# A change to a kernel

A Trainium2 kernel in raw Bass. Each change is traced through the code before it is run; then its result is given, and at the end why.

## The inputs

From the reference program:

~~~python
kernel_name = 'mk_vit_tower_d1_tok_img768_r4_7be031'
~~~

The reference program's inputs, by name, type and shape:

~~~text
x: float32 [8, 3, 128, 128]
L0_tok_W: float32 [192, 768]
L0_tok_b: float32 [192]
L0_attn_wq: float32 [192, 192]
L0_attn_bq: float32 [192]
L0_attn_wk: float32 [192, 192]
L0_attn_bk: float32 [192]
L0_attn_wv: float32 [192, 192]
L0_attn_bv: float32 [192]
L0_attn_wo: float32 [192, 192]
L0_attn_bo: float32 [192]
L0_ffn_phi: float32 [192, 32, 32]
L0_ffn_scale: float32 [1]
L0_ffn_w1: float32 [32, 192, 768]
L0_ffn_b1: float32 [32, 768]
L0_ffn_w2: float32 [32, 768, 192]
L0_ffn_b2: float32 [32, 192]
~~~

## The kernel

This version passes the check below. Parts that the changes do not touch are left out, as marked.

~~~python
import concourse.bass as bass
from concourse import mybir
from contextlib import ExitStack
F32 = mybir.dt.float32
F32R = mybir.dt.float32r
ALU = mybir.AluOpType
ACT = mybir.ActivationFunctionType
AX = mybir.AxisListType
P = 128
B, L, D = 8, 64, 192
DC = D - P
NT = B * L // P
PK = 6
E, S, H = 32, 32, 768
HT = H // P
ROWS = S * B
EG = 4
NG = E // EG
GC = EG * S
EO_IN = 2 * 16
LN_EPS = 1e-5
L2_EPS2 = 1e-24
WARM_UP = 10
SB = S // 2
D1 = D + 1
DC1 = DC + 1
KC, QC, VC, OC = 0, D1, 2 * D1, 3 * D1
PT = E * S // P
W1 = H + H // 2
W2 = HT * D
C_PAIRS = ((0, 2), (1, 4), (3, 5))
BANK_FIRST = (0, 2, 4)
ALL, OWN, REST = slice(0, EG * S), slice(0, S), slice(S, EG * S)
FIRST_SLOTS = (((1, ALL), (0, OWN), (2, OWN), (3, OWN)), ((0, REST), (2, REST), (3, REST)))
MORE = len(FIRST_SLOTS[1])
def vit_block(nc, xT, wtokT, tokbias, wattnA, wattnC, phi, scale, b2, wts, out):
    out_v = out.rearrange("b l d -> (b l) d").rearrange("(t p) d -> p t d", p=P)
    ctx = ExitStack()
    with ctx:
        def sb(name, shape, dt=F32):
            return ctx.enter_context(nc.sbuf_tensor(name, shape, dt))
        def sem(name):
            return ctx.enter_context(nc.semaphore(name))
        raw = sb("raw", [P, EG, W1 + W2 + HT])
        w1h = sb("w1h", [P, 2, W1], F32R)
        w1l = sb("w1l", [P, 2, W1], F32R)
        w2s = sb("w2s", [P, 2, HT, 2 * D], F32R)
        xABh = sb("xABh", [P, EG, ROWS], F32R)
        xABl = sb("xABl", [P, EG, ROWS], F32R)
        xCh = sb("xCh", [P, EG, ROWS], F32R)
        xCl = sb("xCl", [P, EG, ROWS], F32R)
        hf = sb("hf", [P, 2 * HT * ROWS])
        hh = sb("hh", [P, 2, HT, ROWS], F32R)
        hl = sb("hl", [P, 2, HT, ROWS], F32R)
        eol = sb("eol", [P, 2, D])
        eot = sb("eot", [P, 2, D])
        eog = sb("eog", [P, B, D])
        cws = sb("cws", [P, NT, GC])
        cwT = sb("cwT", [P, NT * P])
        dwn = sb("dwn", [P, NT, GC])
        pe_exp = sb("pe_exp", [P, NT, E * S])
        gate = sb("gate", [P, NT, E])
        gexp = sb("gexp", [P, NT, E])
        gateT = sb("gateT", [E, NT * P])
        xnp = sb("xnp", [P, NT, D + DC])
        ident = sb("ident", [P, P])
# ... lines 67 to 79 left out
        b2s = sb("b2s", [E, D])
# ... lines 81 to 95 left out
        sE = sb("sE", [P, NT, E])
        rE = sb("rE", [P, NT, E])
# ... lines 98 to 105 left out
        phCs = hl[:, 0, 0:4, :].rearrange("p t r -> p (t r)")
        prob = cws
        probT = cwT
        R = ctx.enter_context(nc.psum_tensor("R", [P, 4, 512], F32))
        EO = ctx.enter_context(nc.psum_tensor("EO", [P, 2, 512], F32))
        Y = ctx.enter_context(nc.psum_tensor("Y", [P, 2, 512], F32))
        G = 3
        wtok_in, bias_in, attn_in, phi_in, scl_in, b2_in = (
            sem(n) for n in ("wtok_in", "bias_in", "attn_in", "phi_in", "scl_in", "b2_in"))
        tok_in = [sem(f"tok_in{t}") for t in range(NT)]
        w1_in = [sem(f"w1_in{s}") for s in range(EG)]
        w2_in = [sem(f"w2_in{s}") for s in range(EG)]
        eo_in = [sem(f"eo_in{s}") for s in range(EG)]
# ... lines 119 to 127 left out
            sem(n) for n in ("phsq_up", "phss_up", "pinv_up", "phs_up", "phin_up", "phT_mm", "phh_up", "phl_up", "xnh_up"))
        lg_mm, lgm_up, lge_up, nM_up, tE_up, rE_up, gate_up, gT_mm, gT_up = (
            sem(n) for n in ("lg_mm", "lgm_up", "lge_up", "nM_up", "tE_up", "rE_up", "gate_up", "gT_mm", "gT_up"))
        rest_up, rE1_up = sem("rest_up"), sem("rE1_up")
        link_s = sem("dve_link")
        w1_hi, w1_lo, w2_hi, w2_lo = (sem(n) for n in ("w1_hi", "w1_lo", "w2_hi", "w2_lo"))
        pair_mm = sem("pair_mm")
        f1_bank, gelu_bank, h_hi, h_hi1, h_lo = (sem(n) for n in ("f1_bank", "gelu_bank", "h_hi", "h_hi1", "h_lo"))
        f2_bank, eo_cp, eo_add = (sem(n) for n in ("f2_bank", "eo_cp", "eo_add"))
        cws_up, cwT_mm, cwT_up, comb = (sem(n) for n in ("cws_up", "cwT_mm", "cwT_up", "comb"))
        dwn_up, half_comb = sem("dwn_up"), sem("half_comb")
        sl_mm, sl_hi, sl_lo = (sem(n) for n in ("sl_mm", "sl_hi", "sl_lo"))
        block = ctx.enter_context(nc.Block())
        def wait(eng, s, value):
            if not isinstance(value, int) or value > 0:
                eng.wait_ge(s, value)
        def groups(eng, body):
            body(0, True, False)
            with eng.Fori(1, NG - 1) as j:
                body(j, False, False)
            body(NG - 1, False, True)
        def load(slot, e):
            nc.sync.dma_start(raw[:, slot, 0:W1], wts[bass.ds(e, 1), :, 0:W1]).then_inc(w1_in[slot], 16)
            nc.sync.dma_start(raw[:, slot, W1:], wts[bass.ds(e, 1), :, W1:]).then_inc(w2_in[slot], 16)
        def hidden(par, k):
            at = (par * HT + 2 * k) * ROWS
            return hf[:, at:at + 2 * ROWS].rearrange("p (t r) -> p t r", t=2)
        def slot_bank(q, first=False):
            bank = (R[:, G, :], R[:, 2, :], Y[:, 0, :], Y[:, 1, :])[q] if first else R[:, (G, 0, 1, 2)[q], :]
            return bank.rearrange("p (b n) -> p n b", b=4)
        def images(x, par):
            return x[:, :, :].rearrange("p e (s b) -> p (e s) b", b=B)[:, :, par::2]
        def v_bank(t):
            return EO[:, t % 2, D * (t // 2):D * (t // 2) + D]
        def logit_banks(t):
            return (Y[:, :, :], R[:, 0:2, :], Y[:, :, :], EO[:, :, :])[t]
# ... lines 164 to 168 left out
        def _(sp):
# ... lines 170 to 180 left out
            for e in range(EG):
                load(e, e)
            sp.dma_start(b2s[:, :], b2).then_inc(b2_in, 16)
            def body(j, first, last):
                for i in range(EG):
                    e = j * EG + i
                    for r in range(2):
                        sp.wait_ge(eo_add, e * 2 + (r + 1))
                        if i == 0 and r == 0:
                            wait(sp, comb, j)
                        at = S * i + SB * r
                        sp.dma_start(eog[at:at + SB, :, :], eot[:, r, :]).then_inc(eo_in[i], 16)
                    if not last:
                        sp.wait_ge(w1_lo, e + 1)
                        sp.wait_ge(w2_lo, e + 1)
                        sp.wait_ge(gelu_bank, e * 3 + 3)
                        load(i, e + EG)
            groups(sp, body)
            for t in range(2):
                sp.wait_ge(fin_up, t + 1)
                sp.dma_start(out_v[:, 2 * t:2 * t + 2, :], xn[:, 2 * t:2 * t + 2, :]).then_inc(out_done, 16)
            sp.wait_ge(out_done, 32)
        @block.gpsimd
        def _(pool):
# ... lines 205 to 223 left out
            def weights(dst, j, t, scales):
                return nc.gpsimd.tensor_tensor(
                    dst[:, t, :].rearrange("p (e s) -> p e s", s=S),
                    pe_exp[:, t, bass.ds(j * GC, GC)].rearrange("p (e s) -> p e s", s=S),
                    experts_of(scales, j, t), ALU.mult)
            def w1_first(e):
                pool.wait_ge(w1_hi, e + 1)
                nc.gpsimd.tensor_tensor(w1l[:, e, :], raw[:, e, 0:W1], w1h[:, e, :].bitcast(F32),
                                        ALU.subtract).then_inc(w1_lo, 1)
            def w2_first(_):
                pool.wait_ge(w2_hi, 1)
                nc.gpsimd.tensor_tensor(w2s[:, 0, :, D:2 * D], raw[:, 0, W1:W1 + W2].rearrange("p (t d) -> p t d", t=HT),
                                        w2s[:, 0, :, 0:D].bitcast(F32), ALU.subtract).then_inc(w2_lo, 1)
            def first_dwn(t):
                pool.wait_ge(rE_up, t + 1)
                weights(dwn, 0, t, rE).then_inc(dwn_up, 1)
            turns((w1_first, (34.2, 37.5,)), (w2_first, (19.7,)), (pow1, (11.0, 13.4, 16.1, 22.4,)),
                  (phi_pow, (17.5,)), (pow2, (25.5, 31.8, 36.9, 41.5,)), (first_dwn, (40.2, 48.1, 49.0, 50.6,)))
            def body(j, first, last):
                if first:
                    pool.wait_ge(rE1_up, 1)
                    pool.wait_ge(sl_mm, 4)
                    for t in range(NT):
                        weights(dwn, 1, t, rE).then_inc(dwn_up, 1)
                    pool.wait_ge(gate_up, 1)
                wait(pool, cwT_mm, j)
                for t in range(NT):
                    x = weights(cws, j, t, gexp)
                x.then_inc(cws_up, 1)
                if not (first or last):
                    pool.wait_ge(sl_mm, j * 4 + 4)
                    for t in range(NT):
                        weights(dwn, j + 1, t, rE).then_inc(dwn_up, 1)
            groups(pool, body)
        @block.scalar
        def _(act):
# ... lines 260 to 280 left out
            def w1_split(e, par, slot, grp):
                act.wait_ge(w1_in[slot], grp * 16 + 16)
                wait(act, f1_bank, (e - 2) * 3 + 3 if not isinstance(e, int) or e >= 2 else 0)
                nc.scalar.activation(w1h[:, par, :], raw[:, slot, 0:W1], ACT.Copy).then_inc(w1_hi, 1)
            def w2_split(e, par, slot, grp):
                act.wait_ge(w2_in[slot], grp * 16 + 16)
                wait(act, f2_bank, (e - 2) * 2 + 2 if not isinstance(e, int) or e >= 2 else 0)
                nc.scalar.activation(w2s[:, par, :, 0:D],
                                     raw[:, slot, W1:W1 + W2].rearrange("p (t d) -> p t d", t=HT),
                                     ACT.Copy).then_inc(w2_hi, 1)
            def gelu(n, par, slot, grp):
                act.wait_ge(w2_in[slot], grp * 16 + 16)
                wait(act, h_lo, (n - 2) * 3 + 3 if not isinstance(n, int) or n >= 2 else 0)
                for k in range(3):
                    act.wait_ge(f1_bank, n * 3 + (k + 1))
                    for m in range(2):
                        t = 2 * k + m
                        at = par * HT * ROWS + t * ROWS
                        g = nc.scalar.activation(hf[:, at:at + ROWS], R[:, k, m * ROWS:(m + 1) * ROWS], ACT.Gelu,
                                                 bias=raw[:, slot, W1 + W2 + t:W1 + W2 + t + 1])
                    g.then_inc(gelu_bank, 1)
                act.wait_ge(gelu_bank, n * 3 + 2)
                wait(act, f2_bank, (n - 2) * 2 + 2 if not isinstance(n, int) or n >= 2 else 0)
                nc.scalar.activation(hh[:, par, 2:4, :], hidden(par, 1), ACT.Copy).then_inc(h_hi1, 1)
            def slots_hi(jj):
                for q in range(4):
                    x = (xABh, xCh)[q // 2]
                    act.wait_ge(sl_mm, jj * 4 + (q + 1))
                    nc.scalar.activation(images(x, q % 2), slot_bank(q), ACT.Copy).then_inc(sl_hi, 1)
# ... lines 310 to 361 left out
            turns((fold_vo, (7.7,)), (phi_squares, (12.3, 14.9,)), (phi_scale, (19.6, 23.1,)),
# ... lines 363 to 366 left out
                  (logits_rest, (53.8,)), (expert_max, (39.6, 48.3, 48.8, 54.8,)),
                  (slots_hi_first, (52.5, 55.1,)), (gelu_table, (56.5,)),
                  (lambda _: w1_split(0, 0, 0, 0), (32.9,)), (lambda _: w1_split(1, 1, 1, 0), (34.4,)),
                  (lambda _: w2_split(0, 0, 0, 0), (18.4,)))
            gelu(0, 0, 0, 0)
            def body(j, first, last):
                for i in range(EG):
                    e = j * EG + i
                    more = not (last and i == EG - 1)
                    end = last and i == EG - 2
                    if not (last and i >= EG - 2):
                        w1_split(e + 2, i % 2, (i + 2) % EG, j + (i + 2) // EG)
                    if end:
                        w2_split(e + 1, (i + 1) % 2, (i + 1) % EG, j + (i + 1) // EG)
                    if more:
                        gelu(e + 1, (i + 1) % 2, (i + 1) % EG, j + (i + 1) // EG)
                    if more and i != 2:
                        w2_split(e + 1, (i + 1) % 2, (i + 1) % EG, j + (i + 1) // EG)
                    for r in range(2):
                        act.wait_ge(f2_bank, e * 2 + (r + 1))
                        wait(act, eo_add, e * 2 + (r - 1))
                        nc.scalar.activation(eol[:, r, :], EO[:, r, D:2 * D], ACT.Copy).then_inc(eo_cp, 1)
                        if r == 0:
                            if first and i == EG - 1:
                                act.wait_ge(gT_mm, 1)
                                nc.scalar.activation(gateT[:, :], Y[0:E, 0, :], ACT.Copy).then_inc(gT_up, 1)
                            if i == (EG - 1 if first else 1):
                                act.wait_ge(cwT_mm, j + 1)
                                wait(act, comb, j)
                                nc.scalar.activation(cwT[:, :], R[:, G, :], ACT.Copy).then_inc(cwT_up, 1)
                            if i == 2 and not last:
                                slots_hi(j + 1)
                                w2_split(e + 1, (i + 1) % 2, (i + 1) % EG, j + (i + 1) // EG)
            groups(act, body)
        @block.vector
        def _(dve):
            links = [0]
            def link(ins):
                links[0] += 1
                ins.then_inc(link_s, 1)
                dve.wait_ge(link_s, links[0])
            nc.vector.memset(xT2[DC:DC1, 1, :], 1.0).then_inc(ones_up, 1)
            def w1_split(e, par, slot, grp):
                dve.wait_ge(w1_hi, e + 1)
                nc.vector.tensor_tensor(w1l[:, par, :], raw[:, slot, 0:W1], w1h[:, par, :].bitcast(F32),
                                        ALU.subtract).then_inc(w1_lo, 1)
            def w2_split(e, par, slot, grp):
                dve.wait_ge(w2_hi, e + 1)
                nc.vector.tensor_tensor(w2s[:, par, :, D:2 * D],
                                        raw[:, slot, W1:W1 + W2].rearrange("p (t d) -> p t d", t=HT),
                                        w2s[:, par, :, 0:D].bitcast(F32), ALU.subtract).then_inc(w2_lo, 1)
            def h_split(n, par):
                wait(dve, f2_bank, (n - 2) * 2 + 2 if not isinstance(n, int) or n >= 2 else 0)
                def hi(k):
                    dve.wait_ge(gelu_bank, n * 3 + (k + 1))
                    nc.vector.tensor_copy(hh[:, par, 2 * k:2 * k + 2, :], hidden(par, k)).then_inc(h_hi, 1)
                def lo(k):
                    nc.vector.tensor_tensor(hl[:, par, 2 * k:2 * k + 2, :], hidden(par, k),
                                            hh[:, par, 2 * k:2 * k + 2, :].bitcast(F32), ALU.subtract).then_inc(h_lo, 1)
                hi(0)
                dve.wait_ge(h_hi, n * 2 + 1)
                lo(0)
                hi(2)
                dve.wait_ge(h_hi1, n + 1)
                lo(1)
                dve.wait_ge(h_hi, n * 2 + 2)
                lo(2)
            def slots_lo(jj):
                for q in range(4):
                    hi, lo = ((xABh, xABl), (xCh, xCl))[q // 2]
                    dve.wait_ge(sl_hi, jj * 4 + (q + 1) + MORE)
                    nc.vector.tensor_tensor(images(lo, q % 2), slot_bank(q), images(hi, q % 2).bitcast(F32),
                                            ALU.subtract).then_inc(sl_lo, 1)
            def slots_lo_first(part):
                for n, (q, cols) in enumerate(FIRST_SLOTS[part]):
                    hi, lo = ((xABh, xABl), (xCh, xCl))[q // 2]
                    dve.wait_ge(sl_hi, 4 * part + n + 1)
                    nc.vector.tensor_tensor(images(lo, q % 2)[:, cols, :], slot_bank(q, True)[:, cols, :],
                                            images(hi, q % 2)[:, cols, :].bitcast(F32), ALU.subtract).then_inc(sl_lo, 1)
# ... lines 446 to 506 left out
            def sum_of(t, a, b):
                link(nc.vector.tensor_reduce(sE[:, t, a:b], by_expert(pe_exp[:, t, :], a, b), AX.X, ALU.add))
                return nc.vector.reciprocal(rE[:, t, a:b], sE[:, t, a:b])
            def sums(t):
                dve.wait_ge(lge_up, t + 1)
                sum_of(t, 0, EG).then_inc(rE_up, 1)
            def sums_next(_):
                dve.wait_ge(lge_up, NT + 1)
                link(nc.vector.tensor_reduce(sE[:, :, EG:2 * EG],
                                             pe_exp[:, :, GC:2 * GC].rearrange("p t (e s) -> p t e s", s=S), AX.X, ALU.add))
                nc.vector.reciprocal(rE[:, :, EG:2 * EG], sE[:, :, EG:2 * EG]).then_inc(rE1_up, 1)
            def sums_rest(t):
                link(sum_of(t, 2 * EG, E))
            def fold_qk(_):
                dve.wait_ge(gqk_mm, 1)
                nc.vector.tensor_copy(gqk[:, 0, :], Y[:, 0, 0:D1])
                nc.vector.tensor_copy(gqk[0:DC1, 1, :], Y[0:DC1, 1, 0:D1]).then_inc(gqk_up, 1)
# ... lines 524 to 530 left out
            def phi_lo(part):
                for a in range(2):
# ... lines 533 to 537 left out
                    else:
                        nc.vector.tensor_tensor(phCs[DC:P, n], Y[0:DC, a, :], phCs[0:DC, n].bitcast(F32),
                                                ALU.subtract).then_inc(phl_up, 1)
            def xnT_lo(t):
                dve.wait_ge(xnh_up, t + 1)
                nc.vector.tensor_tensor(xABl[:, t, :], R[:, t, 2 * P:4 * P], xABh[:, t, :].bitcast(F32),
                                        ALU.subtract).then_inc(xnT_up, 1)
            def gates(_):
                dve.wait_ge(tE_up, NT)
                link(nc.vector.tensor_tensor(uE[:, :, :], sE[:, :, :], tE[:, :, :], ALU.mult))
                link(nc.vector.tensor_reduce(uS[:, :], uE[:, :, :], AX.X, ALU.add))
                link(nc.vector.reciprocal(ru[:, :], uS[:, :]))
                rub = ru[:, :].unsqueeze(2).broadcast_to([P, NT, E])
                nc.vector.tensor_tensor(gate[:, :, :], uE[:, :, :], rub, ALU.mult)
                nc.vector.tensor_tensor(gexp[:, :, :], tE[:, :, :], rub, ALU.mult).then_inc(gate_up, 1)
            turns((fold_qk, (6.2,)), (phi_sums, (17.2,)), (phi_factor, (19.3,)), (phi_lo, (27.3, 31.9,)),
                  (stats1, (9.8, 12.1, 14.9, 19.5,)), (norm1, (11.8, 14.1, 16.9, 23.1,)),
# ... lines 555 to 558 left out
                  (sums, (39.6, 47.6, 48.5, 50.1,)), (slots_lo_first, (53.9,)))
            sums_next(0)
            slots_lo_first(1)
            h_split(0, 0)
            dve.wait_ge(w1_lo, 2)
            dve.wait_ge(w2_lo, 1)
            def body(j, first, last):
                for i in range(EG):
                    e = j * EG + i
                    more = not (last and i == EG - 1)
                    end = last and i == EG - 2
                    if not (last and i >= EG - 2):
                        w1_split(e + 2, i % 2, (i + 2) % EG, j + (i + 2) // EG)
                    if end:
                        w2_split(e + 1, (i + 1) % 2, (i + 1) % EG, j + (i + 1) // EG)
                    if more:
                        h_split(e + 1, (i + 1) % 2)
                    if first and i < 3:
                        sums_rest(i)
                    if first and i == 2:
                        sums_rest(3)
                        gates(0)
                    if more and i != 2:
                        w2_split(e + 1, (i + 1) % 2, (i + 1) % EG, j + (i + 1) // EG)
                    for r in range(2):
                        dve.wait_ge(eo_cp, e * 2 + (r + 1))
                        if not (first and i == 0):
                            dve.wait_ge(eo_in[(i - 1) % EG], (j + 1 if i else j) * EO_IN)
                        nc.vector.tensor_tensor(eot[:, r, :], EO[:, r, 0:D], eol[:, r, :], ALU.add).then_inc(eo_add, 1)
                        if r == 0 and i == 2 and not last:
                            slots_lo(j + 1)
                            w2_split(e + 1, (i + 1) % 2, (i + 1) % EG, j + (i + 1) // EG)
            groups(dve, body)
            for t in range(2):
                if t == 0:
                    dve.wait_ge(half_comb, 1)
                else:
                    dve.wait_ge(comb, NG)
                nc.vector.tensor_tensor(xn[:, 2 * t:2 * t + 2, :],
                                        Y[:, t, 0:2 * D].rearrange("p (a d) -> p a d", a=2),
                                        h[:, 2 * t:2 * t + 2, :], ALU.add).then_inc(fin_up, 1)
        @block.tensor
        def _(pe):
# ... lines 602 to 611 left out
            def fold_qk(_):
                pe.wait_ge(attn_in, 32)
                fold(Y[:, :, 0:D1], KC, QC, D1).then_inc(gqk_mm, 1)
# ... lines 615 to 684 left out
            def logits(t):
# ... lines 686 to 692 left out
                for a in range(2):
# ... lines 694 to 698 left out
                    mm(bank, xABh[:, t, P:2 * P], phCs[:, n], start=False, stop=False)
                    mm(bank, xABl[:, t, P:2 * P], phCs[:, n], start=False, stop=True).then_inc(lg_mm, 1)
            def slots(jj):
                wait(pe, cwT_up, jj if not isinstance(jj, int) or jj > 1 else 0)
                for part in range(2):
                    cols = slice(P * part, P * part + P)
                    if part == 0:
                        wait(pe, gelu_bank, jj * 12 - 2)
                    else:
                        wait(pe, gelu_bank, jj * 12)
                    for t in range(NT):
                        if part == 0:
                            pe.wait_ge(dwn_up, jj * NT + (t + 1))
                        for par in range(2):
                            rows = slice(L * par, L * par + L)
                            x = mm(R[:, (G, 0, 1, 2)[2 * part + par], GC * t:GC * t + GC], xnp[rows, t, cols],
                                   dwn[rows, t, :], start=True, stop=True)
                            if t == NT - 1:
                                x.then_inc(sl_mm, 1)
# ... lines 718 to 734 left out
                  (pT, (22.4, 26.6, 31.3, 36.7,)), (attend, (23.5, 29.8, 32.3, 37.4,)),
                  (t2, (26.8, 35.8, 38.8, 44.8,)), (phi_T, (24.5, 28.8,)), (logits, (33.4, 39.4, 42.0, 47.7,)),
                  (slots_first, (50.2, 50.2, 50.2, 51.9,)))
            def f1(n, par, slot):
                pe.wait_ge(w1_lo, n + 1)
                wait(pe, gelu_bank, n * 3)
                def hidden_bank(t):
                    return R[:, t // 2, (t % 2) * ROWS:(t % 2) * ROWS + ROWS]
                products = ((w1h, xABh, xCh), (w1h, xABl, xCl), (w1l, xABh, xCh))
                for q, pair in enumerate(C_PAIRS):
                    c = slice(H + P * q, H + P * q + P)
                    if q == 2:
                        pe.wait_ge(pair_mm, n + 1)
                    for p, (w, _, x) in enumerate(products):
                        for half, t in enumerate(pair):
                            rows = slice(DC * half, DC * half + DC)
                            y = mm(hidden_bank(t), w[rows, par, c], x[rows, slot, :],
                               start=(p == 0 and t in BANK_FIRST), stop=False, skip_group_check=True)
                    if q == 0:
                        y.then_inc(pair_mm, 1)
                for t in range(HT):
                    c = slice(P * t, P * t + P)
                    for p, (w, x, _) in enumerate(products):
                        y = mm(hidden_bank(t), w[:, par, c], x[:, slot, :], start=False, stop=(p == 2),
                               skip_group_check=True)
                    if t % 2:
                        y.then_inc(f1_bank, 1)
            def f2(e, par, r):
                if r == 0:
                    pe.wait_ge(h_lo, e * 3 + 3)
                    pe.wait_ge(w2_lo, e + 1)
                wait(pe, eo_add, e * 2 + (r - 1))
                for t in range(HT):
                    rows = slice(P * r, P * r + P)
                    mm(EO[:, r, 0:2 * D], hh[:, par, t, rows], w2s[:, par, t, :], start=(t == 0), stop=False)
                    x = mm(EO[:, r, 0:D], hl[:, par, t, rows], w2s[:, par, t, 0:D], start=False, stop=(t == HT - 1))
                x.then_inc(f2_bank, 1)
            def combine(j, last):
                pe.wait_ge(cwT_up, j + 1)
                for experts in ((range(EG - 1), range(EG - 1, EG)) if last else (range(EG),)):
                    for i in experts:
                        pe.wait_ge(eo_in[i], j * EO_IN + EO_IN)
                    rows = slice(S * experts[0], S * (experts[-1] + 1))
                    for b in range(B):
                        half, at = L * (b % 2), D * ((b // 2) % 2)
                        x = mm(Y[half:half + L, b // 4, at:at + D], cwT[rows, L * b:L * b + L], eog[rows, b, :],
                               start=False, stop=last and experts[-1] == EG - 1, skip_group_check=True)
                        if last and experts[-1] == EG - 1 and b == B // 2 - 1:
                            x.then_inc(half_comb, 1)
                x.then_inc(comb, 1)
            pe.wait_ge(sl_lo, 4)
            f1(0, 0, 0)
            pe.wait_ge(sl_lo, 4 + MORE)
            pe.wait_ge(rest_up, 1)
            def body(j, first, last):
                for i in range(EG):
                    e = j * EG + i
                    if not (last and i == EG - 1):
                        if i == EG - 1:
                            pe.wait_ge(sl_lo, j * 4 + 8 + MORE)
                        f1(e + 1, (i + 1) % 2, (i + 1) % EG)
                    f2(e, i % 2, 0)
                    if i == 0 and not first:
                        combine(j - 1, False)
                    if first and i == EG - 1:
                        pe.wait_ge(gate_up, 1)
                        for t in range(NT):
                            x = nc.tensor.transpose(Y[0:E, 0, P * t:P * t + P], gate[:, t, :], ident[:, :])
                        x.then_inc(gT_mm, 1)
                    if i == (EG - 1 if first else 1):
                        pe.wait_ge(cws_up, j + 1)
                        pe.wait_ge(sl_lo, j * 4 + 4 + MORE)
                        for t in range(NT):
                            x = nc.tensor.transpose(R[:, G, P * t:P * t + P], cws[:, t, :], ident[:, :])
                        x.then_inc(cwT_mm, 1)
                    if i == 2 and not last:
                        slots(j + 1)
                    f2(e, i % 2, 1)
                    if first and i == EG - 1:
                        pe.wait_ge(gT_up, 1)
                        pe.wait_ge(b2_in, 16)
                        for t in range(NT):
                            mm(Y[:, t // 2, D * (t % 2):D * (t % 2) + D], gateT[:, P * t:P * t + P], b2s[:, :],
                               start=(t % 2 == 0), stop=False, skip_group_check=True)
            groups(pe, body)
            combine(NG - 1, True)
_INS = ["xT", "wtokT", "tokbias", "wattnA", "wattnC", "phi", "scale", "b2", "wts"]
def kernel(**inputs):
# ... lines 823 to 825 left out
    def t(name):
        return np.asarray(inputs[name])
# ... lines 828 to 830 left out
    for at, c in ((KC, "k"), (QC, "q"), (VC, "v")):
# ... lines 832 to 854 left out
    args = [nc.dram_tensor(f"{k}_dram", arrays[k].shape, mybir.dt.from_np(arrays[k].dtype), kind="ExternalInput").ap()
            for k in _INS]
    args.append(nc.dram_tensor("out_dram", (B, L, D), F32, kind="ExternalOutput").ap())
# ... lines 858 to 861 left out
~~~

## The check

Each version is built for the chip and then run in the instruction-level simulator with its race detector on. The run must end, and the outputs must be finite and agree with the reference within bounds. A version can fail by a data race, a semaphore race, a deadlock, NaN or inf, wrong values, a read of memory that it has not written, or a refusal by the build. The simulator fills memory that was never written with NaN and refuses most reads of bytes that still belong to an earlier tile.

## Change 1, to the kernel above

~~~diff
--- before.py
+++ after.py
@@ -53,7 +53,8 @@
         hh = sb("hh", [P, 2, HT, ROWS], F32R)
         hl = sb("hl", [P, 2, HT, ROWS], F32R)
         eol = sb("eol", [P, 2, D])
-        eot = sb("eot", [P, 2, D])
+        tree = sb("tree", [P, E - 2 * EG, S // 2])
+        eot = sb("eot", [P, 4, D])
         eog = sb("eog", [P, B, D])
         cws = sb("cws", [P, NT, GC])
         cwT = sb("cwT", [P, NT * P])
@@ -106,10 +107,11 @@
         phCs = hl[:, 0, 0:4, :].rearrange("p t r -> p (t r)")
         prob = cws
         probT = cwT
-        R = ctx.enter_context(nc.psum_tensor("R", [P, 4, 512], F32))
-        EO = ctx.enter_context(nc.psum_tensor("EO", [P, 2, 512], F32))
+        R = ctx.enter_context(nc.psum_tensor("R", [P, 6, 512], F32))
+        EO = R[:, 4:6, :]
         Y = ctx.enter_context(nc.psum_tensor("Y", [P, 2, 512], F32))
         G = 3
+        SLOT_BANKS = (0, 1, 2, 5)
         wtok_in, bias_in, attn_in, phi_in, scl_in, b2_in = (
             sem(n) for n in ("wtok_in", "bias_in", "attn_in", "phi_in", "scl_in", "b2_in"))
         tok_in = [sem(f"tok_in{t}") for t in range(NT)]
@@ -128,7 +130,7 @@
             sem(n) for n in ("phsq_up", "phss_up", "pinv_up", "phs_up", "phin_up", "phT_mm", "phh_up", "phl_up", "xnh_up"))
         lg_mm, lgm_up, lge_up, nM_up, tE_up, rE_up, gate_up, gT_mm, gT_up = (
             sem(n) for n in ("lg_mm", "lgm_up", "lge_up", "nM_up", "tE_up", "rE_up", "gate_up", "gT_mm", "gT_up"))
-        rest_up, rE1_up = sem("rest_up"), sem("rE1_up")
+        rest_up, rE1_up, rest_sum, tree_up = (sem(n) for n in ("rest_up", "rE1_up", "rest_sum", "tree_up"))
         link_s = sem("dve_link")
         w1_hi, w1_lo, w2_hi, w2_lo = (sem(n) for n in ("w1_hi", "w1_lo", "w2_hi", "w2_lo"))
         pair_mm = sem("pair_mm")
@@ -153,8 +155,12 @@
             at = (par * HT + 2 * k) * ROWS
             return hf[:, at:at + 2 * ROWS].rearrange("p (t r) -> p t r", t=2)
         def slot_bank(q, first=False):
-            bank = (R[:, G, :], R[:, 2, :], Y[:, 0, :], Y[:, 1, :])[q] if first else R[:, (G, 0, 1, 2)[q], :]
+            bank = (R[:, G, :], R[:, 2, :], Y[:, 0, :], Y[:, 1, :])[q] if first else R[:, SLOT_BANKS[q], :]
             return bank.rearrange("p (b n) -> p n b", b=4)
+        def f1_bank_of(u, second, k):
+            return R[:, 3 * (u ^ second) + k, :]
+        def f2_bank_of(u, second, r):
+            return R[:, ((0, 1), (2, 0))[second][r] if u == 0 else 3 + r, :]
         def images(x, par):
             return x[:, :, :].rearrange("p e (s b) -> p (e s) b", b=B)[:, :, par::2]
         def v_bank(t):
@@ -189,7 +195,7 @@
                         if i == 0 and r == 0:
                             wait(sp, comb, j)
                         at = S * i + SB * r
-                        sp.dma_start(eog[at:at + SB, :, :], eot[:, r, :]).then_inc(eo_in[i], 16)
+                        sp.dma_start(eog[at:at + SB, :, :], eot[:, 2 * (i % 2) + r, :]).then_inc(eo_in[i], 16)
                     if not last:
                         sp.wait_ge(w1_lo, e + 1)
                         sp.wait_ge(w2_lo, e + 1)
@@ -230,10 +236,25 @@
                 pool.wait_ge(w1_hi, e + 1)
                 nc.gpsimd.tensor_tensor(w1l[:, e, :], raw[:, e, 0:W1], w1h[:, e, :].bitcast(F32),
                                         ALU.subtract).then_inc(w1_lo, 1)
-            def w2_first(_):
-                pool.wait_ge(w2_hi, 1)
-                nc.gpsimd.tensor_tensor(w2s[:, 0, :, D:2 * D], raw[:, 0, W1:W1 + W2].rearrange("p (t d) -> p t d", t=HT),
-                                        w2s[:, 0, :, 0:D].bitcast(F32), ALU.subtract).then_inc(w2_lo, 1)
+            def w2_first(e):
+                pool.wait_ge(w2_hi, e + 1)
+                nc.gpsimd.tensor_tensor(w2s[:, e, :, D:2 * D], raw[:, e, W1:W1 + W2].rearrange("p (t d) -> p t d", t=HT),
+                                        w2s[:, e, :, 0:D].bitcast(F32), ALU.subtract).then_inc(w2_lo, 1)
+            halvings = [0]
+            def sums_rest(t):
+                wait(pool, rest_sum, t)
+                x = pe_exp[:, t, 2 * GC:].rearrange("p (e s) -> p e s", s=S)
+                width = S
+                while width > 1:
+                    width //= 2
+                    to = tree[:, :, 0:width] if width > 1 else sE[:, t, 2 * EG:E].unsqueeze(2)
+                    y = nc.gpsimd.tensor_tensor(to, x[:, :, 0:width], x[:, :, width:2 * width], ALU.add)
+                    x = tree
+                    if width > 1:
+                        halvings[0] += 1
+                        y.then_inc(tree_up, 1)
+                        pool.wait_ge(tree_up, halvings[0])
+                y.then_inc(rest_sum, 1)
             def first_dwn(t):
                 pool.wait_ge(rE_up, t + 1)
                 weights(dwn, 0, t, rE).then_inc(dwn_up, 1)
@@ -245,6 +266,9 @@
                     pool.wait_ge(sl_mm, 4)
                     for t in range(NT):
                         weights(dwn, 1, t, rE).then_inc(dwn_up, 1)
+                    w2_first(1)
+                    for t in range(NT):
+                        sums_rest(t)
                     pool.wait_ge(gate_up, 1)
                 wait(pool, cwT_mm, j)
                 for t in range(NT):
@@ -296,7 +320,8 @@
                     for m in range(2):
                         t = 2 * k + m
                         at = par * HT * ROWS + t * ROWS
-                        g = nc.scalar.activation(hf[:, at:at + ROWS], R[:, k, m * ROWS:(m + 1) * ROWS], ACT.Gelu,
+                        g = nc.scalar.activation(hf[:, at:at + ROWS],
+                                                 f1_bank_of(slot // 2, par, k)[:, m * ROWS:(m + 1) * ROWS], ACT.Gelu,
                                                  bias=raw[:, slot, W1 + W2 + t:W1 + W2 + t + 1])
                     g.then_inc(gelu_bank, 1)
                 act.wait_ge(gelu_bank, n * 3 + 2)
@@ -367,36 +392,41 @@
                   (logits_rest, (53.8,)), (expert_max, (39.6, 48.3, 48.8, 54.8,)),
                   (slots_hi_first, (52.5, 55.1,)), (gelu_table, (56.5,)),
                   (lambda _: w1_split(0, 0, 0, 0), (32.9,)), (lambda _: w1_split(1, 1, 1, 0), (34.4,)),
-                  (lambda _: w2_split(0, 0, 0, 0), (18.4,)))
-            gelu(0, 0, 0, 0)
+                  (lambda e: w2_split(e, e, e, 0), (18.4, 43.0,)))
             def body(j, first, last):
-                for i in range(EG):
-                    e = j * EG + i
-                    more = not (last and i == EG - 1)
-                    end = last and i == EG - 2
-                    if not (last and i >= EG - 2):
-                        w1_split(e + 2, i % 2, (i + 2) % EG, j + (i + 2) // EG)
-                    if end:
-                        w2_split(e + 1, (i + 1) % 2, (i + 1) % EG, j + (i + 1) // EG)
-                    if more:
-                        gelu(e + 1, (i + 1) % 2, (i + 1) % EG, j + (i + 1) // EG)
-                    if more and i != 2:
-                        w2_split(e + 1, (i + 1) % 2, (i + 1) % EG, j + (i + 1) // EG)
-                    for r in range(2):
+                for u in range(2):
+                    a, i = j * EG + 2 * u, 2 * u
+                    more = not (last and u == 1)
+                    grp, nxt = j + u, (2 * u + 2) % EG
+                    def low_copy(second, r):
+                        e = a + second
                         act.wait_ge(f2_bank, e * 2 + (r + 1))
                         wait(act, eo_add, e * 2 + (r - 1))
-                        nc.scalar.activation(eol[:, r, :], EO[:, r, D:2 * D], ACT.Copy).then_inc(eo_cp, 1)
-                        if r == 0:
-                            if first and i == EG - 1:
-                                act.wait_ge(gT_mm, 1)
-                                nc.scalar.activation(gateT[:, :], Y[0:E, 0, :], ACT.Copy).then_inc(gT_up, 1)
-                            if i == (EG - 1 if first else 1):
-                                act.wait_ge(cwT_mm, j + 1)
-                                wait(act, comb, j)
-                                nc.scalar.activation(cwT[:, :], R[:, G, :], ACT.Copy).then_inc(cwT_up, 1)
-                            if i == 2 and not last:
-                                slots_hi(j + 1)
-                                w2_split(e + 1, (i + 1) % 2, (i + 1) % EG, j + (i + 1) // EG)
+                        nc.scalar.activation(eol[:, r, :], f2_bank_of(u, second, r)[:, D:2 * D],
+                                             ACT.Copy).then_inc(eo_cp, 1)
+                    gelu(a, 0, i, j)
+                    gelu(a + 1, 1, i + 1, j)
+                    if more:
+                        w1_split(a + 2, 0, nxt, grp)
+                    low_copy(0, 0)
+                    if more:
+                        w1_split(a + 3, 1, nxt + 1, grp)
+                    low_copy(0, 1)
+                    if u == 1 and not last:
+                        slots_hi(j + 1)
+                    if first and u == 1:
+                        act.wait_ge(gT_mm, 1)
+                        nc.scalar.activation(gateT[:, :], Y[0:E, 0, :], ACT.Copy).then_inc(gT_up, 1)
+                    if u == (1 if first else 0):
+                        act.wait_ge(cwT_mm, j + 1)
+                        wait(act, comb, j)
+                        nc.scalar.activation(cwT[:, :], Y[:, 1, :] if first else R[:, G, :], ACT.Copy).then_inc(cwT_up, 1)
+                    if more:
+                        w2_split(a + 2, 0, nxt, grp)
+                    low_copy(1, 0)
+                    low_copy(1, 1)
+                    if more:
+                        w2_split(a + 3, 1, nxt + 1, grp)
             groups(act, body)
         @block.vector
         def _(dve):
@@ -515,8 +545,6 @@
                 link(nc.vector.tensor_reduce(sE[:, :, EG:2 * EG],
                                              pe_exp[:, :, GC:2 * GC].rearrange("p t (e s) -> p t e s", s=S), AX.X, ALU.add))
                 nc.vector.reciprocal(rE[:, :, EG:2 * EG], sE[:, :, EG:2 * EG]).then_inc(rE1_up, 1)
-            def sums_rest(t):
-                link(sum_of(t, 2 * EG, E))
             def fold_qk(_):
                 dve.wait_ge(gqk_mm, 1)
                 nc.vector.tensor_copy(gqk[:, 0, :], Y[:, 0, 0:D1])
@@ -544,6 +572,8 @@
                                         ALU.subtract).then_inc(xnT_up, 1)
             def gates(_):
                 dve.wait_ge(tE_up, NT)
+                dve.wait_ge(rest_sum, NT)
+                link(nc.vector.reciprocal(rE[:, :, 2 * EG:], sE[:, :, 2 * EG:]))
                 link(nc.vector.tensor_tensor(uE[:, :, :], sE[:, :, :], tE[:, :, :], ALU.mult))
                 link(nc.vector.tensor_reduce(uS[:, :], uE[:, :, :], AX.X, ALU.add))
                 link(nc.vector.reciprocal(ru[:, :], uS[:, :]))
@@ -559,35 +589,41 @@
                   (sums, (39.6, 47.6, 48.5, 50.1,)), (slots_lo_first, (53.9,)))
             sums_next(0)
             slots_lo_first(1)
-            h_split(0, 0)
-            dve.wait_ge(w1_lo, 2)
-            dve.wait_ge(w2_lo, 1)
             def body(j, first, last):
-                for i in range(EG):
-                    e = j * EG + i
-                    more = not (last and i == EG - 1)
-                    end = last and i == EG - 2
-                    if not (last and i >= EG - 2):
-                        w1_split(e + 2, i % 2, (i + 2) % EG, j + (i + 2) // EG)
-                    if end:
-                        w2_split(e + 1, (i + 1) % 2, (i + 1) % EG, j + (i + 1) // EG)
+                for u in range(2):
+                    a, i = j * EG + 2 * u, 2 * u
+                    more = not (last and u == 1)
+                    grp, nxt = j + u, (2 * u + 2) % EG
+                    def add_low(second, r):
+                        e = a + second
+                        dve.wait_ge(eo_cp, e * 2 + (r + 1))
+                        if u == 1:
+                            dve.wait_ge(eo_in[second], j * EO_IN + EO_IN)
+                        elif not first:
+                            dve.wait_ge(eo_in[2 + second], j * EO_IN)
+                        nc.vector.tensor_tensor(eot[:, 2 * second + r, :], f2_bank_of(u, second, r)[:, 0:D], eol[:, r, :],
+                                                ALU.add).then_inc(eo_add, 1)
+                    h_split(a, 0)
+                    if first and u == 1:
+                        gates(0)
+                    h_split(a + 1, 1)
+                    if first and u == 0:
+                        dve.wait_ge(w1_lo, 2)
+                        dve.wait_ge(w2_lo, 2)
                     if more:
-                        h_split(e + 1, (i + 1) % 2)
-                    if first and i < 3:
-                        sums_rest(i)
-                    if first and i == 2:
-                        sums_rest(3)
-                        gates(0)
-                    if more and i != 2:
-                        w2_split(e + 1, (i + 1) % 2, (i + 1) % EG, j + (i + 1) // EG)
-                    for r in range(2):
-                        dve.wait_ge(eo_cp, e * 2 + (r + 1))
-                        if not (first and i == 0):
-                            dve.wait_ge(eo_in[(i - 1) % EG], (j + 1 if i else j) * EO_IN)
-                        nc.vector.tensor_tensor(eot[:, r, :], EO[:, r, 0:D], eol[:, r, :], ALU.add).then_inc(eo_add, 1)
-                        if r == 0 and i == 2 and not last:
-                            slots_lo(j + 1)
-                            w2_split(e + 1, (i + 1) % 2, (i + 1) % EG, j + (i + 1) // EG)
+                        w1_split(a + 2, 0, nxt, grp)
+                    add_low(0, 0)
+                    if more:
+                        w1_split(a + 3, 1, nxt + 1, grp)
+                    add_low(0, 1)
+                    if u == 1 and not last:
+                        slots_lo(j + 1)
+                    if more:
+                        w2_split(a + 2, 0, nxt, grp)
+                    add_low(1, 0)
+                    add_low(1, 1)
+                    if more:
+                        w2_split(a + 3, 1, nxt + 1, grp)
             groups(dve, body)
             for t in range(2):
                 if t == 0:
@@ -699,19 +735,15 @@
                     mm(bank, xABh[:, t, P:2 * P], phCs[:, n], start=False, stop=False)
                     mm(bank, xABl[:, t, P:2 * P], phCs[:, n], start=False, stop=True).then_inc(lg_mm, 1)
             def slots(jj):
-                wait(pe, cwT_up, jj if not isinstance(jj, int) or jj > 1 else 0)
+                pe.wait_ge(gelu_bank, jj * 12)
                 for part in range(2):
                     cols = slice(P * part, P * part + P)
-                    if part == 0:
-                        wait(pe, gelu_bank, jj * 12 - 2)
-                    else:
-                        wait(pe, gelu_bank, jj * 12)
                     for t in range(NT):
                         if part == 0:
                             pe.wait_ge(dwn_up, jj * NT + (t + 1))
                         for par in range(2):
                             rows = slice(L * par, L * par + L)
-                            x = mm(R[:, (G, 0, 1, 2)[2 * part + par], GC * t:GC * t + GC], xnp[rows, t, cols],
+                            x = mm(R[:, SLOT_BANKS[2 * part + par], GC * t:GC * t + GC], xnp[rows, t, cols],
                                    dwn[rows, t, :], start=True, stop=True)
                             if t == NT - 1:
                                 x.then_inc(sl_mm, 1)
@@ -735,39 +767,68 @@
                   (pT, (22.4, 26.6, 31.3, 36.7,)), (attend, (23.5, 29.8, 32.3, 37.4,)),
                   (t2, (26.8, 35.8, 38.8, 44.8,)), (phi_T, (24.5, 28.8,)), (logits, (33.4, 39.4, 42.0, 47.7,)),
                   (slots_first, (50.2, 50.2, 50.2, 51.9,)))
-            def f1(n, par, slot):
-                pe.wait_ge(w1_lo, n + 1)
-                wait(pe, gelu_bank, n * 3)
-                def hidden_bank(t):
-                    return R[:, t // 2, (t % 2) * ROWS:(t % 2) * ROWS + ROWS]
-                products = ((w1h, xABh, xCh), (w1h, xABl, xCl), (w1l, xABh, xCh))
-                for q, pair in enumerate(C_PAIRS):
-                    c = slice(H + P * q, H + P * q + P)
-                    if q == 2:
-                        pe.wait_ge(pair_mm, n + 1)
-                    for p, (w, _, x) in enumerate(products):
-                        for half, t in enumerate(pair):
-                            rows = slice(DC * half, DC * half + DC)
-                            y = mm(hidden_bank(t), w[rows, par, c], x[rows, slot, :],
-                               start=(p == 0 and t in BANK_FIRST), stop=False, skip_group_check=True)
-                    if q == 0:
-                        y.then_inc(pair_mm, 1)
+            def f1_pair(a, j, u):
+                c_products = ((w1h, xCh), (w1h, xCl), (w1l, xCh))
+                a_products = ((w1h, xABh), (w1h, xABl), (w1l, xABh))
+                def tile_of(second, t):
+                    return f1_bank_of(u, second, t // 2)[:, (t % 2) * ROWS:(t % 2) * ROWS + ROWS]
+                def full_rows(second):
+                    slot = 2 * u + second
+                    for t in range(HT):
+                        c = slice(P * t, P * t + P)
+                        for p, (w, x) in enumerate(a_products):
+                            y = mm(tile_of(second, t), w[:, second, c], x[:, slot, :],
+                                   start=(not second and p == 0 and t % 2 == 0), stop=(second == 1 and p == 2),
+                                   skip_group_check=True)
+                        if second and t % 2:
+                            y.then_inc(f1_bank, 1)
+                def half_rows(second):
+                    slot = 2 * u + second
+                    for q, pair in enumerate(C_PAIRS):
+                        c = slice(H + P * q, H + P * q + P)
+                        if q == 2:
+                            pe.wait_ge(pair_mm, a + (second + 1))
+                        for p, (w, x) in enumerate(c_products):
+                            for half, t in enumerate(pair):
+                                rows = slice(DC * half, DC * half + DC)
+                                y = mm(tile_of(second, t), w[rows, second, c], x[rows, slot, :],
+                                       start=(second == 1 and p == 0 and t in BANK_FIRST),
+                                       stop=(second == 0 and p == 2), skip_group_check=True)
+                                if not second and p == 2 and t in (3, 4, 5):
+                                    y.then_inc(f1_bank, 1)
+                        if q == 0:
+                            y.then_inc(pair_mm, 1)
+                first = isinstance(a, int) and a == 0
+                pe.wait_ge(w1_lo, a + 1)
+                wait(pe, gelu_bank, a * 3)
+                if u == 0:
+                    pe.wait_ge(sl_lo, 2 if first else j * 4 + 4 + MORE)
+                elif not (isinstance(a, int) and a < EG):
+                    pe.wait_ge(cwT_up, j + 1)
+                full_rows(0)
+                if first:
+                    pe.wait_ge(sl_lo, 4)
+                half_rows(0)
+                pe.wait_ge(w1_lo, a + 2)
+                wait(pe, eo_add, a * 2)
+                if first:
+                    pe.wait_ge(sl_lo, 4 + MORE)
+                    pe.wait_ge(rest_up, 1)
+                half_rows(1)
+                full_rows(1)
+            def f2(e, u, second, r):
+                par = second
+                bank = f2_bank_of(u, second, r)
+                if r == 0:
+                    pe.wait_ge(w2_lo, e + 1)
+                if second and not (u == 0 and r == 0):
+                    pe.wait_ge(eo_add, e * 2 - (1 if u == 0 or r == 0 else 0))
                 for t in range(HT):
-                    c = slice(P * t, P * t + P)
-                    for p, (w, x, _) in enumerate(products):
-                        y = mm(hidden_bank(t), w[:, par, c], x[:, slot, :], start=False, stop=(p == 2),
-                               skip_group_check=True)
-                    if t % 2:
-                        y.then_inc(f1_bank, 1)
-            def f2(e, par, r):
-                if r == 0:
-                    pe.wait_ge(h_lo, e * 3 + 3)
-                    pe.wait_ge(w2_lo, e + 1)
-                wait(pe, eo_add, e * 2 + (r - 1))
-                for t in range(HT):
+                    if r == 0 and t % 2 == 0:
+                        pe.wait_ge(h_lo, e * 3 + (t // 2 + 1))
                     rows = slice(P * r, P * r + P)
-                    mm(EO[:, r, 0:2 * D], hh[:, par, t, rows], w2s[:, par, t, :], start=(t == 0), stop=False)
-                    x = mm(EO[:, r, 0:D], hl[:, par, t, rows], w2s[:, par, t, 0:D], start=False, stop=(t == HT - 1))
+                    mm(bank[:, 0:2 * D], hh[:, par, t, rows], w2s[:, par, t, :], start=(t == 0), stop=False)
+                    x = mm(bank[:, 0:D], hl[:, par, t, rows], w2s[:, par, t, 0:D], start=False, stop=(t == HT - 1))
                 x.then_inc(f2_bank, 1)
             def combine(j, last):
                 pe.wait_ge(cwT_up, j + 1)
@@ -782,40 +843,42 @@
                         if last and experts[-1] == EG - 1 and b == B // 2 - 1:
                             x.then_inc(half_comb, 1)
                 x.then_inc(comb, 1)
-            pe.wait_ge(sl_lo, 4)
-            f1(0, 0, 0)
-            pe.wait_ge(sl_lo, 4 + MORE)
-            pe.wait_ge(rest_up, 1)
+            def gate_transposes():
+                pe.wait_ge(gate_up, 1)
+                for t in range(NT):
+                    x = nc.tensor.transpose(Y[0:E, 0, P * t:P * t + P], gate[:, t, :], ident[:, :])
+                x.then_inc(gT_mm, 1)
+            def weight_transposes(j, bank):
+                pe.wait_ge(cws_up, j + 1)
+                for t in range(NT):
+                    x = nc.tensor.transpose(bank[:, P * t:P * t + P], cws[:, t, :], ident[:, :])
+                x.then_inc(cwT_mm, 1)
+            def output_bias():
+                pe.wait_ge(gT_up, 1)
+                pe.wait_ge(cwT_up, 1)
+                pe.wait_ge(b2_in, 16)
+                for t in range(NT):
+                    mm(Y[:, t // 2, D * (t % 2):D * (t % 2) + D], gateT[:, P * t:P * t + P], b2s[:, :],
+                       start=(t % 2 == 0), stop=False, skip_group_check=True)
             def body(j, first, last):
-                for i in range(EG):
-                    e = j * EG + i
-                    if not (last and i == EG - 1):
-                        if i == EG - 1:
-                            pe.wait_ge(sl_lo, j * 4 + 8 + MORE)
-                        f1(e + 1, (i + 1) % 2, (i + 1) % EG)
-                    f2(e, i % 2, 0)
-                    if i == 0 and not first:
+                for u in range(2):
+                    a = j * EG + 2 * u
+                    f1_pair(a, j, u)
+                    if u == 0 and not first:
                         combine(j - 1, False)
-                    if first and i == EG - 1:
-                        pe.wait_ge(gate_up, 1)
-                        for t in range(NT):
-                            x = nc.tensor.transpose(Y[0:E, 0, P * t:P * t + P], gate[:, t, :], ident[:, :])
-                        x.then_inc(gT_mm, 1)
-                    if i == (EG - 1 if first else 1):
-                        pe.wait_ge(cws_up, j + 1)
-                        pe.wait_ge(sl_lo, j * 4 + 4 + MORE)
-                        for t in range(NT):
-                            x = nc.tensor.transpose(R[:, G, P * t:P * t + P], cws[:, t, :], ident[:, :])
-                        x.then_inc(cwT_mm, 1)
-                    if i == 2 and not last:
+                    f2(a, u, 0, 0)
+                    f2(a, u, 0, 1)
+                    if u == 0 and not first:
+                        weight_transposes(j, R[:, G, :])
+                    if u == 1 and not last:
                         slots(j + 1)
-                    f2(e, i % 2, 1)
-                    if first and i == EG - 1:
-                        pe.wait_ge(gT_up, 1)
-                        pe.wait_ge(b2_in, 16)
-                        for t in range(NT):
-                            mm(Y[:, t // 2, D * (t % 2):D * (t % 2) + D], gateT[:, P * t:P * t + P], b2s[:, :],
-                               start=(t % 2 == 0), stop=False, skip_group_check=True)
+                    if u == 1 and first:
+                        gate_transposes()
+                        weight_transposes(j, Y[:, 1, :])
+                    f2(a + 1, u, 1, 0)
+                    f2(a + 1, u, 1, 1)
+                    if u == 1 and first:
+                        output_bias()
             groups(pe, body)
             combine(NG - 1, True)
 _INS = ["xT", "wtokT", "tokbias", "wattnA", "wattnC", "phi", "scale", "b2", "wts"]
~~~

### Trace

1. The diff in order.
- SBUF: adds `tree` [P,24,16], and `eot` goes from 2 to 4 rows.
- PSUM: `R` grows to 6 banks, `EO` becomes `R[:, 4:6, :]`, `SLOT_BANKS = (0,1,2,5)`.
- Semaphores: `rest_sum`, `tree_up`.
- Helpers: `f1_bank_of`, `f2_bank_of`.
- SP: the eot row is `2 * (i % 2) + r`.
- Pool: `w2_first(1)` and a halving `sums_rest`.
- ACT: `gelu` reads new banks, an early `w2_split(1)` is added, and the body walks expert pairs.
- DVE: `sums_rest` is removed, `gates` adds a reciprocal, and the body walks pairs.
- PE: `slots`, `f1_pair`, `f2`, and transposes into `R[:, G, :]` or `Y[:, 1, :]`.

2. Space. PSUM holds 6 + 2 = 8 banks of 2 KiB, which fits exactly. SBUF grows by 24*16*4 = 1536 B plus 2*192*4 = 1536 B. The total cannot be formed because declarations are left out.

3. Bank table.
- u=0: f1 of expert a uses R0,1,2 and f1 of a+1 uses R3,4,5. f2(a) uses R0,R1; f2(a+1) uses R2,R0.
- u=1: f1(a) uses R3,4,5 and f1(a+1) uses R0,1,2. f2 of both uses R3,R4.
- Slots use R0,1,2,5. The weight transposes use `R[:, G, :]` = R3 for j>=1 at u=0, and Y1 for j=0.

4. Are the pool halvings legal and ordered? Widths run 16, 8, 4, 2, 1. The first four write `tree`, each with a `tree_up` increment and a wait on 4t+1..4t+4. The last writes `sE[:, t, 8:32]` and increments `rest_sum`. The next t waits `rest_sum` >= t before overwriting `tree`. All operands are in SBUF, and in-place outputs match the first input exactly. `gates` waits for `rest_sum` 4 before reading sE. The writer of `pe_exp[:, t, 2*GC:]` is in lines left out; pool reaches it through `rE1_up`, behind `lge_up` NT+1. Whether that count covers the last columns is not visible.

5. Does `w2_lo` have two unordered incrementers? Pool makes values 1 and 2. DVE waits `w1_lo` 2 and `w2_lo` 2 before its first split, so its increments start at 3. Pool's second one needs `w2_hi` 2, which ACT gives in its turns. The order holds.

6. f1 flags for a=0. `full_rows(0)` starts each bank at even t over 128 partitions; the odd tile finds its bits clear and overwrites. `half_rows(0)` accumulates. Its `f1_bank` increments come at t=4, t=3 and t=5. By t=4, tiles 0 and 1 have been issued; by t=3, tile 2; by t=5, everything. The Trainium skill's TensorE page says matmuls complete in program order even across row tiles, so counts 1, 2, 3 mean banks 0, 1, 2. Row tiles 0 and 64 share a bank only for t=2 and t=3, where `pair_mm` a+1 or a+2 separates them.

7. Reuse of banks by f1.
- u=0, j=1, a=4: R0,1,2 were read by slots_lo, and `sl_lo` >= 4+4+3 = 11 covers that (7 at first, +4 per group). R3,4 held f2 of experts 2 and 3, covered by `eo_add` 8. R5 was a slot bank, covered by the same `sl_lo`.
- u=1, a=6: R3 held transposes, covered by `cwT_up` 2; R3,4,5 hidden reads by `gelu_bank` 18; R0,1,2 by `eo_add` 12.
- Start, a=0: R2 was the par 1 slot bank, read by `sl_lo` 1. R3 is covered by `sl_lo` 7, and R4,R5 are meant to be covered by `rest_up` (its line is left out).

8. Reuse by f2. At u=0, f2(a+1, r1) into R0 waits `eo_add` 2a+1. At u=1, f2(a+1) waits 2a+1, then 2a+2. f2(a) waits `h_lo` up to 3a+3, so gelu(a) has read its three banks. Into R2, f2(a+1, r0) follows the same gelu(a). These close.

9. eot rows. At u=1, j, row 2*second+r waits `eo_in[second]` >= 32j+32; at u=0, j>=1, `eo_in[2+second]` >= 32j. Both r copies of the earlier owner are counted in full. In the last group the same counts apply, with j=7 giving 256 and 224. eog is guarded by `comb` j.

10. Cycle check for group 0, u=1. PE f2(2), then slots(1) needs `gelu_bank` 12 and `dwn_up` 8, then `gate_up`. DVE gates follow h_split(2) and need pool's `rest_sum`; pool needs `rE1_up`, `sl_mm` 4 and `w2_hi` 2, all earlier. ACT reaches the gT and cwT copies after slots_hi(1). No cycle appears.

11. Weight transposes at u=0 in later groups. PE order for j=1, a=4 is: `f1_pair(4)`, which writes R3,4,5 for expert 5; `combine(0)`; `f2(4, r0)`; `f2(4, r1)`; then `weight_transposes(j, R[:, G, :])`, which overwrites R3. The reader of R3 is ACT `gelu(5, 1, 1, 1)` with k=0: `f1_bank_of(0, 1, 0)` = R[:, 3, :]. It increments `gelu_bank` to 16. Does PE know of that count before the transposes?

12. Waits PE makes before that point:
- `w1_lo` 5 and 6, `gelu_bank` 12, `sl_lo` 11 and `eo_add` 8: all before or inside f1.
- combine: `cwT_up` 1 and `eo_in[0..3]` 32, about group 0.
- f2(4): `w2_lo` 5, made in the earlier pair, and `h_lo` 13..15. Those follow gelu(4) only; ACT issues gelu(5) afterwards.
- f2 with `second` = 0 makes no `eo_add` wait.
- `cws_up` 2: pool waits `cwT_mm` 1 and older counts, nothing of gelu(5).

None of these carries `gelu_bank` 16. The DVE h_split(5) that would is first observed by PE in f2(5), after the transposes.

13. Could an indirect chain close it? `f2_bank` and `eo_add` of expert 4 come after gelu(5) on ACT, since `low_copy(0, 0)` stands behind both gelus, but PE waits on those only in f2(5). So the R3 write by PE and the R3 read by ACT are unordered, in the same bank and the same quadrants. The same holds for a middle trip j=3 (a=12, `gelu_bank` 40 needed, 36 waited) and for j=7 (a=28, 88 needed, 84 waited). Before the change hidden banks were R0..2, so G=3 did not overlap them. In group 0 the transposes go to Y1, so the fault starts at group 1.

14. Weighing. Flags, bank reuse by f1 and f2, eot rows, semaphore counts and progress close. The one open place is the transposes into R3 against gelu of the second expert. On a usual schedule the matmuls of full_rows, combine and f2 give ACT time, so values may well come out right, but no semaphore orders the pair. A race detector following the waits should report it in group 1. A lesser unseen doubt is the pool read of the last pe_exp columns, which would also be a race. Forecast: a data race on PSUM bank 3.

Verdict before the run: it fails with a data race (chance of passing: 10 in 100).

### Result

The version failed with a data race.

~~~text
PsumBankConflict: PSUM bank conflict (core 0): PE WRITE(R) and the earlier Activation READ(R) both use PSUM bank 3, partitions 0-31, and nothing orders them: the earlier instruction is Activation instruction #141 and engine PE is only synchronized with Activation instructions through #139.
Prior Instruction I-793 : ACT Activation out=[dt.float32@hf_set+1792:[[3072, 128], [1, 256]]] in=[dt.float32@R_set+1792:[[3072, 128], [1, 256]], dt.float32@raw_set+4615:[[9240, 128], [1, 1]], 1, 0] func=ActivationFunctionType.Gelu  update:S[gelu_bank]++1
Current Instruction I-2346 :  PE Matmult wait:S[cws_up]>=R[PE_tmp_2343] out=[dt.float32@R_set+1536:[[3072, 128], [1, 128]]] in=[dt.float32@ident_set:[[128, 128], [1, 128]], dt.float32@cws_set:[[512, 128], [1, 128]]] start_tensor_calc=True stop_tensor_calc=True is_transpose=True tile_size=(128, 128) tile_position=(0, 0) 
~~~

## Trying a fix

Steps 11 to 13 found this. I-793 is `gelu(5)` on tile 1, reading bank 3 and making `gelu_bank` 16; I-2346 is the first `cws` transpose of group 1. PE knows Activation only through #139 and needs #141, so it must wait for `gelu_bank` at `j * 12 + 4`.

~~~diff
--- before.py
+++ after.py
@@ -870,4 +870,5 @@
                     f2(a, u, 0, 1)
                     if u == 0 and not first:
+                        pe.wait_ge(gelu_bank, j * 12 + 4)
                         weight_transposes(j, R[:, G, :])
                     if u == 1 and not last:
~~~

Expert `a + 1` is 4j + 1, so its bank 3 reads end at count 3(4j + 1) + 1 = 12j + 4, which is 16 at j = 1 and 88 at j = 7. `gelu(a + 1)` needs only `f1_pair` and the previous pair's `f2`, both earlier on PE, so no cycle forms. Group 0 already ran. What remains is a second hidden fault in later groups; bank reuse, `eot` rows and counts recount cleanly there. Chance of passing: 88 in 100.

The patched version passed the check.

The pass bears out the missing wait; the patched version was not run on a chip. The patch cures the fault and gives up only the overlap of the transposes with `gelu(a + 1)`, k=0. Group 0 transposes into `Y[:, 1, :]` and needs no such wait. "must wait" is too strong: `h_lo` at 12j + 4 would also do. "needs only" leaves out `w2_in` and `h_lo`.

## Why change 1 failed

The message and the Trainium skill's PSUM page give the rule: accesses by two engines must be ordered per bank and quadrant. Before the change the hidden banks were R0 to R2, so the transposes in bank 3 met no GELU read. On a chip an overlap raises `PSUM_COLLISION` and returns wrong reads, and an early write would replace unread values; how often is not run.

The trace in hindsight. The forecast was right, by the real cause. Steps 11 to 13 decided it, and their counts hold at j=1, j=3 and j=7.

One statement in step 13 is false: `f2_bank` of expert 4 is incremented by PE's own matmuls in `f2`, not after `gelu(5)` on ACT, and PE never waits on it. The part about `eo_add` holds, since its increments follow ACT's `low_copy`, so the step's conclusion stands.

Step 4 left open whether Pool's `rE1_up` wait covers the last `pe_exp` columns, and step 7 left the `rest_up` line unseen. Both rest on left-out lines. The patched version keeps that code and passed, so the check finds no race there. The same pass supports the closures of bank reuse, `eot` rows and progress.

To carry over. When a change moves matmul outputs into more PSUM banks, list every other user of each newly used bank, in the same trip and in the trips beside it, transposes included. For each two accesses by different engines to one bank and quadrant, find the wait, or the chain of waits, that orders them.
